# A change to a kernel

A Trainium2 kernel in Tile for eight cores. Each change is traced through the code before it is run; then its result is given, and at the end why.

## The inputs

From the reference program:

~~~python
kernel_name = 'mk_xattn_ffn_d2_seqx_r4_316195'
~~~

The reference program's inputs, by name, type and shape, before any split over the cores:

~~~text
x: bfloat16 [16, 112, 256]
ctx_1024: bfloat16 [16, 375, 256]
L0_xattn_Wq: bfloat16 [256, 256]
L0_xattn_bq: bfloat16 [256]
L0_xattn_Wk: bfloat16 [256, 256]
L0_xattn_bk: bfloat16 [256]
L0_xattn_Wv: bfloat16 [256, 256]
L0_xattn_bv: bfloat16 [256]
L0_xattn_Wo: bfloat16 [256, 256]
L0_xattn_bo: bfloat16 [256]
L0_ffn_classifier_weight: bfloat16 [40, 256]
L0_ffn_e_score_correction_bias: bfloat16 [40]
L0_ffn_gate_up_proj: bfloat16 [40, 256, 256]
L0_ffn_down_proj: bfloat16 [32, 256, 128]
L1_xattn_Wq: bfloat16 [256, 256]
L1_xattn_bq: bfloat16 [256]
L1_xattn_Wk: bfloat16 [256, 256]
L1_xattn_bk: bfloat16 [256]
L1_xattn_Wv: bfloat16 [256, 256]
L1_xattn_bv: bfloat16 [256]
L1_xattn_Wp: bfloat16 [256, 256]
L1_xattn_bp: bfloat16 [256]
L1_ffn_w_gate: bfloat16 [704, 256]
L1_ffn_w_up: bfloat16 [704, 256]
L1_ffn_w_down: bfloat16 [256, 704]
~~~

## The kernel

This version passes the check below. Parts that the changes do not touch are left out, as marked.

~~~python
from concourse import bass, mybir
AF = mybir.ActivationFunctionType
OP = mybir.AluOpType
AX = mybir.AxisListType
BF = mybir.dt.bfloat16
F16 = mybir.dt.float16
F32 = mybir.dt.float32
F32R = mybir.dt.float32r
I32 = mybir.dt.int32
NT = 112
H = 256
NC = 384
# ... lines 13 to 21 left out
def kernel(tc, ins, outs):
    nc = tc.nc
    V, S, G, T = nc.vector, nc.scalar, nc.gpsimd, nc.tensor
    out = outs[0]
    with (
        tc.sbuf_pool(name="cst", bufs=1) as cst,
        tc.sbuf_pool(name="wk", bufs=2) as wk,
        tc.sbuf_pool(name="wk3", bufs=2) as wk3,
        tc.tile_pool(name="ps_s", bufs=2, space=bass.MemoryType.PSUM) as ps_s,
        tc.tile_pool(name="ps_o", bufs=1, space=bass.MemoryType.PSUM) as ps_o,
        tc.tile_pool(name="ps_g", bufs=3, space=bass.MemoryType.PSUM) as ps_g,
        tc.tile_pool(name="ps_w", bufs=1, space=bass.MemoryType.PSUM) as ps_w,
        tc.tile_pool(name="ps_a", bufs=1, space=bass.MemoryType.PSUM) as ps_a,
    ):
        def ps(pool, dt=F32):
            n = 512 if dt in (F32, F32R) else 1024
            return pool.tile([128, n], dt, tag="t", name="ps")
        onesf = cst.tile([128, 128], F32, name="onesf")
        G.memset(onesf[:], 1.0)
        identf = cst.tile([128, 128], F32, name="identf")
        G.affine_select(out=identf[:], in_=onesf[:], compare_op=OP.is_equal, fill=0.0, base=0,
                        pattern=[[-1, 128]], channel_multiplier=1)
        ident = cst.tile([128, 128], F16, name="ident")
        V.tensor_copy(out=ident[:], in_=identf[:])
        identb = cst.tile([128, 128], BF, name="identb")
        V.tensor_copy(out=identb[:], in_=identf[:])
        mhalf = cst.tile([128, 1], F32, name="mhalf")
        V.memset(mhalf[:], -0.5)
        ma = cst.tile([128, 1], F32, name="ma")
        mb = cst.tile([128, 1], F32, name="mb")
        cmask = cst.tile([128, 1], F32, name="cmask")
        G.affine_select(out=ma[:], in_=onesf[:, 0:1], compare_op=OP.is_ge, fill=0.0, base=111,
                        pattern=[[0, 1]], channel_multiplier=-1)
        G.affine_select(out=mb[:], in_=onesf[:, 0:1], compare_op=OP.is_ge, fill=0.0, base=-121,
                        pattern=[[0, 1]], channel_multiplier=1)
        V.tensor_tensor(out=cmask[:], in0=ma[:], in1=mb[:], op=OP.add)
        pidx = cst.tile([128, 1], I32, name="pidx")
        G.iota(pidx[:], pattern=[[0, 1]], base=0, channel_multiplier=1)
        pand = cst.tile([128, 1], I32, name="pand")
        V.tensor_single_scalar(out=pand[:], in_=pidx[:], scalar=16, op=OP.bitwise_and)
        pf = cst.tile([128, 1], F32, name="pf")
        V.tensor_copy(out=pf[:], in_=pand[:])
        qmask = cst.tile([128, 2, 2], F32, name="qmask")
        for L, sc in ((0, 0.25), (1, -0.25)):
            last_const = V.tensor_scalar(out=qmask[:, L, 1:2], in0=pf[:], scalar1=sc / 16.0, scalar2=None, op0=OP.mult)
            V.tensor_scalar(out=qmask[:, L, 0:1], in0=pf[:], scalar1=-sc / 16.0, scalar2=sc, op0=OP.mult, op1=OP.add)
        selc = cst.tile([128, 32], F32, name="selc")
        G.tensor_tensor(out=selc[:], in0=identf[:, 0:32], in1=identf[:, 32:64], op=OP.add)
        sel = cst.tile([128, 32], F16, name="sel")
        G.tensor_copy(out=sel[:], in_=selc[:])
        x_in = []
        for b in range(2):
            t = cst.tile([NT, H], BF, name=f"xin{b}")
            nc.scalar.dma_start(out=t[:], in_=ins["x"][b])
            x_in.append(t)
        ctxT = cst.tile([128, 2, 2, NC], BF, name="ctxT")
        def ld_ctx(b):
            c = ins["ctx_1024"][b]
            nc.sync.dma_start_transpose(out=ctxT[:, :, b, 0:368], in_=c[0:368, :])
            nc.sync.dma_start_transpose(out=ctxT[:, :, b, 368:384], in_=c[359:375, :])
        wqT, wkT, woT = {}, {}, {}
        wvT = cst.tile([128, 2, 512], BF, name="wvT")
        def ld_w(dst, name):
            nc.sync.dma_start_transpose(out=dst, in_=ins[name][:, :])
        for L in range(2):
            wqT[L] = cst.tile([128, 2, H], BF, name=f"wqT{L}")
            wkT[L] = cst.tile([128, 2, H], BF, name=f"wkT{L}")
            woT[L] = cst.tile([128, 2, H], BF, name=f"woT{L}")
        p0, p1 = "L0_xattn_", "L1_xattn_"
        wnat = {}
        for n in (p0 + "Wk", p0 + "Wq", p0 + "Wv", p1 + "Wv", p0 + "Wo"):
            t = cst.tile([128, 2, H], BF, name="n_" + n)
            q = nc.scalar if n in (p0 + "Wk", p0 + "Wq") else nc.sync
            q.dma_start(out=t[:], in_=ins[n].rearrange("(a p) h -> p a h", p=128))
            wnat[n] = t
            if n == p0 + "Wq":
                ld_ctx(0)
        ld_ctx(1)
        wcn = cst.tile([40, H], BF, name="wcn")
        nc.sync.dma_start(out=wcn[:], in_=ins["L0_ffn_classifier_weight"][:, :])
        wcT = cst.tile([128, 2, 40], BF, name="wcT")
        fw_n = cst.tile([88, 2, H], BF, name="fw_n")
        fw_d = cst.tile([128, 176], BF, name="fw_d")
        def ld_ffn():
            nc.sync.dma_start(out=fw_n[:, 0, :], in_=ins["L1_ffn_w_gate"][:, :])
            nc.sync.dma_start(out=fw_n[:, 1, :], in_=ins["L1_ffn_w_up"][:, :])
            for q in range(4):
                nc.sync.dma_start(out=fw_d[q * 32:(q + 1) * 32, :], in_=ins["L1_ffn_w_down"][:, q * 176:(q + 1) * 176])
        ld_ffn()
        bcol = cst.tile([128, 4, 2], BF, name="bcol")
        bqc = cst.tile([128, 4, 2], F32, name="bqc")
        bob = cst.tile([NT, 2, H], BF, name="bob")
        bof = [cst.tile([NT, H], F32, name=f"bof{L}") for L in range(2)]
        ebias = cst.tile([NT, 40], BF, name="ebias")
        def ld_bias():
            for i, n in enumerate((p0 + "bq", p0 + "bv", p1 + "bq", p1 + "bv")):
                G.dma_start(out=bcol[:, i, :], in_=ins[n].rearrange("(m p) -> p m", p=128))
            for i, n in enumerate((p0 + "bo", p1 + "bp")):
                G.dma_start(out=bob[:, i, :],
                                    in_=ins[n].rearrange("(o h) -> o h", o=1).broadcast_to([NT, H]))
            G.dma_start(
                out=ebias[:],
# ... lines 124 to 129 stand in the diff
                T.matmul(p[:NT, :H], bcol[:, 2 * L + 1, m:m + 1].broadcast_to([128, NT]), woT[L][:, m, :],
                         start=m == 0, stop=m == 1)
            V.tensor_tensor(out=bof[L][:], in0=p[:NT, :H], in1=bob[:, L, :], op=OP.add)
        gu = ins["L0_ffn_gate_up_proj"].rearrange("e i h -> (e i) h")
        dn = ins["L0_ffn_down_proj"].rearrange("e h i -> (e h) i")
        wgu, wdn = [], []
        for g in range(8):
            t = cst.tile([128, 2, 1024], BF, name=f"wgu{g}")
            nc.sync.dma_start_transpose(out=t[:], in_=gu[g * 1024:(g + 1) * 1024, :])
            wgu.append(t)
            t = cst.tile([128, 1, 1024], BF, name=f"wdn{g}")
            nc.sync.dma_start_transpose(out=t[:], in_=dn[g * 1024:(g + 1) * 1024, :])
            wdn.append(t)
            if g == 1:
                ld_w(wkT[1][:], p1 + "Wk")
                ld_w(wqT[1][:], p1 + "Wq")
                ld_w(woT[1][:], p1 + "Wp")
        kT = {}
        vt = {}
        e_t = {}
        for L in range(2):
            for b in range(2):
                kT[L, b] = cst.tile([128, 2, NC], F32R if L == 0 else F16, name=f"kT{L}{b}")
        for b in range(2):
            v = cst.tile([128, 3, 32, 17], F16, name=f"v{b}")
            V.memset(v[:, 0:2, :, 16:17], 1.0)
            V.tensor_copy(out=v[:, 2, :, 16], in_=cmask[:].broadcast_to([128, 32]))
            vt[b] = v
        for b in range(2):
            t = cst.tile([128, 2, 12 * 224 + 16], BF, name=f"e{b}")
            G.memset(t[:, :, 12 * 224:], 0.0)
            e_t[b] = t
        whl = [cst.tile([NT, 128], F16, name=f"whl{b}") for b in range(2)]
        for b in range(2):
            V.memset(whl[b][:, 64:128], 0.0)
        def layernorm(x, sx, hl):
            st = wk.tile([NT, 6], F32, name="st" + sx, bufs=1)
            mv = wk.tile([NT, 2], F32, name="mv" + sx, bufs=1)
            rs = wk.tile([NT, 2], F32, name="rs" + sx, bufs=1)
            V.bn_stats(out=st[:], in_=x[:])
            V.bn_aggr(out=mv[:], in_=st[:])
            V.tensor_scalar(out=rs[:, 0:1], in0=mv[:, 1:2], scalar1=1e-5, scalar2=None, op0=OP.add)
            G.tensor_tensor(out=rs[:, 1:2], in0=rs[:, 0:1], in1=mhalf[:NT, :], op=OP.pow)
            xn = wk.tile([NT, H], F32, name="xn" + sx, bufs=1)
            xh = wk.tile([NT, 2, H], F16, name="xh" + sx, bufs=1)
            def norm(o):
                V.tensor_scalar(out=o, in0=x[:], scalar1=mv[:, 0:1], scalar2=rs[:, 1:2],
                                op0=OP.subtract, op1=OP.mult)
            if hl:
                norm(xh[:, 0, :])
            norm(xn[:])
            if hl:
                V.tensor_tensor(out=xh[:, 1, :], in0=xn[:], in1=xh[:, 0, :], op=OP.subtract)
            return xn, xh
        def transposed(src, pool, dt=F16, nb=4, dst=None):
            p = ps(pool, dt)
            for i in range(nb):
# ... lines 187 to 232 stand in the diff
                o = pq[:, m * NT:(m + 1) * NT]
                for i in range(4):
                    T.matmul(o, wqT[L][:, i % 2, m * 128:(m + 1) * 128], xT[:, i * NT:(i + 1) * NT],
                             start=i == 0, stop=i == 3)
            for m in range(2):
                qi = V.scalar_tensor_tensor(
                    out=qp[:, m], in0=pq[:, m * NT:(m + 1) * NT].unsqueeze(1).broadcast_to([128, 2, NT]),
# ... lines 240 to 246 stand in the diff
            def av(jp):
                for m in range(2):
                    for h in range(4 * jp, 4 * jp + 4):
                        j, par = h // 2, h % 2
                        hd = m * 8 + h
                        for k in range(3):
# ... lines 253 to 258 stand in the diff
                    sp = {j: ps(pools[(ci + jp) % 2] if pools else pool) for j in js}
                    for i, (m, k) in enumerate(combo):
                        for j in js:
                            T.matmul(sp[j][:, i * 224:(i + 1) * 224],
                                     kT[L, b][32 * j:32 * j + 32, m, k * 128:(k + 1) * 128],
                                     qp[32 * j:32 * j + 32, m].rearrange("p a c -> p (a c)"),
                                     start=True, stop=True, tile_position=(32 * j, 0))
                    for j in js:
                        m0, k0 = combo[0]
                        if m0 == combo[1][0]:
                            dst = ev[m0][:, j, 0:2, :]
                        else:
                            c0 = (j * 3 + 2) * 224
# ... lines 272 to 281 stand in the diff
            rz = wk.tile([NT, 16], F32, name="rz")
            V.reciprocal(out=rz[:], in_=pov[:, :, 16])
            on = wk.tile([NT, H], F32, name="on")
            oh = wk.tile([NT, 2, H], F16, name="oh")
            V.tensor_tensor(out=on[:].rearrange("p (h d) -> p h d", d=16), in0=pov[:, :, 0:16],
# ... lines 287 to 371 stand in the diff
                return t.rearrange("p (a c) -> p a c", c=16)
            am = pool.tile([P, nb], F32, name="fq_am" + sx)
            V.tensor_reduce(out=am[:], in_=b3(src), axis=AX.X, op=OP.max, apply_absolute_value=True)
            sc = pool.tile([P, nb], F32, name="fq_sc" + sx)
            V.tensor_scalar(out=sc[:], in0=am[:], scalar1=TIE / 6.0, scalar2=1e-12, op0=OP.mult, op1=OP.max)
            iv = pool.tile([P, nb], F32, name="fq_iv" + sx)
            V.reciprocal(out=iv[:], in_=sc[:])
            y = pool.tile([P, n], F32, name="fq_y" + sx)
            M.tensor_tensor(out=b3(y[:]), in0=b3(src), in1=iv[:].unsqueeze(2).broadcast_to([P, nb, 16]), op=OP.mult)
            u = pool.tile([P, n], F32, name="fq_u" + sx)
            S.activation(out=u[:], in_=y[:], func=AF.Abs, scale=MAGIC)
            V.scalar_tensor_tensor(out=y[:], in0=u[:], scalar=1.25 * MAGIC, in1=y[:], op0=OP.max, op1=OP.add)
            V.scalar_tensor_tensor(out=y[:], in0=u[:], scalar=1.25 * MAGIC, in1=y[:], op0=OP.max, op1=OP.subtract)
            V.tensor_scalar(out=sc[:], in0=am[:], scalar1=-1.0 / 6.0, scalar2=-1e-12, op0=OP.mult, op1=OP.min)
            M.tensor_tensor(out=b3(dst), in0=b3(y[:]), in1=sc[:].unsqueeze(2).broadcast_to([P, nb, 16]), op=OP.mult)
        wmine = cst.tile([128, 544], BF, name="wmine")
        wall = cst.tile([128, 8, 544], BF, name="wall")
        fT = [wall[:, :, u * 176:(u + 1) * 176].bitcast(F16).rearrange("p r (k c) -> p k r c", k=2) for u in range(2)]
# ... lines 390 to 413 stand in the diff
                (recv,) = cc.sems
                cc.remote_dma_broadcast_einops(wall[:], wmine[:], remote_sem=recv, repeat="R p f -> S p R f")
# ... lines 416 to 427 stand in the diff
                pp = []
                for wT_ in fT:
                    p = ps(pools[c])
                    for k in range(2):
                        T.matmul(p[:NT, :352], xT[:, k * NT:(k + 1) * NT], wT_[:, k, c * 4:(c + 1) * 4, :],
                                 start=k == 0, stop=k == 1)
                    pp.append(p)
                sg = wk.tile([NT, 352], F32, name="fsg")
                S.activation(out=sg[:], in_=pp[0][:NT, :352], func=AF.Tanh, scale=0.5)
                h = wk.tile([NT, 352], F32, name="fh")
                V.scalar_tensor_tensor(out=sg[:], in0=sg[:], scalar=1.0, in1=pp[0][:NT, :352],
                                       op0=OP.add, op1=OP.mult)
# ... lines 440 to 493 stand in the diff
            (recv,) = cc.sems
            cc.remote_dma_broadcast_einops(every, mine[:].rearrange("p a h -> p (a h)"), remote_sem=recv,
                                           repeat="R p f -> S p R f")
            cc.wait_inc(recv, 16, acquire=[every])
        ov = out.rearrange("(r b) t h -> t r b h", b=2)
        ev = every.rearrange("p r (b h) -> p r b h", b=2)
        nc.sync.dma_start(out=ov, in_=ev)
~~~

## The check

Each version is built for the chip and then run in the instruction-level simulator with its race detector on. The run must end, and the outputs must be finite and agree with the reference within bounds. A version can fail by a data race, a semaphore race, a deadlock, NaN or inf, wrong values, a read of memory that it has not written, or a refusal by the build. The simulator fills memory that was never written with NaN and refuses most reads of bytes that still belong to an earlier tile. Tile gives a tile its slot at its first write; tiles of one tag take their slots in the order in which the code first writes them, while other ready work may be reordered; a deadlock over slots is found when the kernel is built.

## Change 1, to the kernel above

~~~diff
--- before.py
+++ after.py
@@ -124,6 +124,10 @@
                 in_=ins["L0_ffn_e_score_correction_bias"].rearrange("(o h) -> o h", o=1).broadcast_to([NT, 40]),
             )
             V.tensor_copy(out=bqc[:], in_=bcol[:])
+        def bias_loads():
+            yield 0, 0.1
+            ld_bias()
+            yield 0, 0
         def out_bias(L, pool):
             p = ps(pool)
             for m in range(2):
@@ -187,46 +191,123 @@
                 T.transpose(p[:, i * NT:(i + 1) * NT], src[:, i * 128:(i + 1) * 128],
                             (ident if dt == F16 else identb)[:NT, :NT])
             V.tensor_copy(out=dst[:, 0:nb * NT], in_=p[:, 0:nb * NT])
-        def pe_w(name, dst, eng):
-            p = ps(ps_g, BF)
+        class Interleaver:
+            def __init__(self):
+                self.t, self.done, self.streams = 0.0, {}, []
+            def add(self, prio, gen):
+                self.streams.append([prio, len(self.streams), gen, 0.0, None])
+            def run(self):
+                while self.streams:
+                    self.streams.sort(key=lambda x: x[:2])
+                    soonest, pick = None, None
+                    for st in self.streams:
+                        ready = st[3]
+                        if st[4] is not None:
+                            if st[4] not in self.done:
+                                continue
+                            ready = max(ready, self.done[st[4]])
+                        if ready <= self.t:
+                            pick = st
+                            break
+                        if soonest is None or ready < soonest:
+                            soonest = ready
+                    if pick is None:
+                        assert soonest is not None
+                        self.t = soonest
+                        continue
+                    pick[4] = None
+                    try:
+                        r = next(pick[2])
+                    except StopIteration:
+                        self.streams.remove(pick)
+                        continue
+                    if r[0] == "need":
+                        pick[4] = r[1]
+                        continue
+                    self.t += r[0]
+                    pick[3] = self.t + r[1]
+                    for key, d in r[2] if len(r) > 2 else ():
+                        self.done[key] = self.t + d
+        def pe_w(name, dst, eng, pool):
+            p = ps(pool, BF)
             pv = p[:, 0:512].rearrange("p (k r) -> p k r", k=2)
             for k in range(2):
                 for a in range(2):
                     T.transpose(pv[:, k, a * 128:(a + 1) * 128], wnat[name][:, a, k * 128:(k + 1) * 128], identb[:])
             eng(out=dst, in_=pv)
-        def pe_wc():
+        def kv_tile(L, b, m, pool, eng):
+            p = ps(pool)
+            for k in range(2):
+                T.matmul(p[:, :NC], wkT[L][:, k, m * 128:(m + 1) * 128], ctxT[:, k, b, :],
+                         start=k == 0, stop=k == 1)
+            eng(out=kT[L, b][:, m, :], in_=p[:, :NC])
+        def v_tile(b, blk, pool, on_act):
+            p = ps(pool)
+            for k in range(2):
+                T.matmul(p[:], ctxT[:, k, b, blk * 128:(blk + 1) * 128], wvT[:, k, :],
+                         start=k == 0, stop=k == 1)
+            src, dst = p[:].rearrange("p (h d) -> p h d", d=16), vt[b][:, blk, :, 0:16]
+            if blk == 2 and on_act:
+                S.activation(out=dst, in_=src, func=AF.Copy, scale=cmask[:])
+            elif blk == 2:
+                V.tensor_scalar(out=dst, in0=src, scalar1=cmask[:], scalar2=None, op0=OP.mult)
+            elif on_act:
+                S.copy(out=dst, in_=src)
+            else:
+                V.tensor_copy(out=dst, in_=src)
+        def setup0():
+            yield 0, 4.9
+            pe_w(p0 + "Wk", wkT[0][:], S.copy, ps_s)
+            yield 0.45, 0.0
+            pe_w(p0 + "Wq", wqT[0][:], V.tensor_copy, ps_s)
+            yield 0.45, 0.5, [("wq", 0.7)]
+            for m in range(2):
+                kv_tile(0, 0, m, ps_s, S.copy)
+                yield 0.7, 0.0, [(("k", 0, 0), 0.7)]
+            pe_w(p0 + "Wv", wvT[:, :, 0:256], V.tensor_copy, ps_w)
+            pe_w(p1 + "Wv", wvT[:, :, 256:512], S.copy, ps_a)
+            yield 0.9, 0.8
+            for blk in range(3):
+                v_tile(0, blk, ps_s, False)
+                yield 0.8, 0.0, [(("v", 0), 0.8)]
+            pe_w(p0 + "Wo", woT[0][:], V.tensor_copy, ps_w)
+            yield 0.4, 0.6
+            out_bias(0, ps_w)
+            yield 0.3, 0.0, [("wo", 0.8)]
+        def setup1():
+            yield "need", ("v", 0)
+            for m in range(2):
+                kv_tile(0, 1, m, ps_w, V.tensor_copy)
+                yield 0.5, 0.6, [(("k", 0, 1), 0.7)]
             p = ps(ps_w, BF)
             for k in range(2):
                 T.transpose(p[:, k * 40:(k + 1) * 40], wcn[:, k * 128:(k + 1) * 128], identb[:40, :40])
             V.tensor_copy(out=wcT[:].rearrange("p k e -> p (k e)"), in_=p[:, 0:80])
-        def kv_proj(L, b, pool, eng):
-            for m in range(2):
-                p = ps(pool)
-                for k in range(2):
-                    T.matmul(p[:, :NC], wkT[L][:, k, m * 128:(m + 1) * 128], ctxT[:, k, b, :],
-                             start=k == 0, stop=k == 1)
-                eng(out=kT[L, b][:, m, :], in_=p[:, :NC])
-                yield
-        def v_proj(b, pool):
+            yield 0.1, 0.3, [("wc", 0.3)]
             for blk in range(3):
-                p = ps(pool)
-                for k in range(2):
-                    T.matmul(p[:], ctxT[:, k, b, blk * 128:(blk + 1) * 128], wvT[:, k, :],
-                             start=k == 0, stop=k == 1)
-                src = p[:].rearrange("p (h d) -> p h d", d=16)
-                if blk == 2 and b == 1:
-                    V.tensor_scalar(out=vt[b][:, blk, :, 0:16], in0=src, scalar1=cmask[:], scalar2=None, op0=OP.mult)
-                elif blk == 2:
-                    S.activation(out=vt[b][:, blk, :, 0:16], in_=src, func=AF.Copy, scale=cmask[:])
-                else:
-                    V.tensor_copy(out=vt[b][:, blk, :, 0:16], in_=src)
-                yield
-        q_done = {}
+                v_tile(1, blk, ps_w, False)
+                yield 0.6, 0.8, [(("v", 1), 0.8)]
+        def setup2():
+            yield "need", "wo"
+            yield "need", ("v", 1)
+            yield 0, 0.5
+            for b in range(2):
+                for m in range(2):
+                    kv_tile(1, b, m, ps_w, V.tensor_copy)
+                    yield 0.5, 0.8, [(("k", 1, b), 0.7)]
+            out_bias(1, ps_w)
+            yield 0.3, 1.0
+            yield from ffn_weights()
         def attention(L, b, x, x_new, pool, pool_o, pools=None):
+            if L == 1:
+                yield "need", ("x2", b)
+            slack = 1.6 if (L, b) in ((0, 1), (1, 0)) else 1.0
             xn, xh = layernorm(x, f"a{b}", True)
-            yield
+            yield 0, (3.2 + 3.4 * (L == 0)) * slack
+            yield "need", "wq"
             xT = wk.tile([128, 4 * NT], F16, name="xT")
             transposed(xh[:].rearrange("p a h -> p (a h)"), pool, dst=xT)
+            yield 0.25, 0.7 * slack
             qp = wk.tile([128, 2, 2, NT], F32R if L == 0 else F16, name=f"qp{L}")
             pq = ps(pool)
             for m in range(2):
@@ -240,7 +321,8 @@
                     scalar=bqc[:, 2 * L, m:m + 1], in1=qmask[:, L, :].unsqueeze(2).broadcast_to([128, 2, NT]),
                     op0=OP.add, op1=OP.mult)
             q_done[L, b] = qi
-            yield
+            yield 0.45, 1.1 * slack, [(("q", L, b), 1.0)]
+            yield "need", ("k", L, b)
             e = e_t[b][:].bitcast(F16) if L == 0 else e_t[b][:]
             ev = [e[:, m, 0:12 * 224].rearrange("p (j k c) -> p j k c", j=4, k=3) for m in range(2)]
             po = ps(pool_o)
@@ -253,6 +335,7 @@
                             off = (j * 3 + k) * 224 + par * NT
                             T.matmul(po[:, hd * 17:(hd + 1) * 17], e[:, m, off:off + 128],
                                      vt[b][:, k, L * 16 + hd, :], start=k == 0, stop=k == 2)
+            wide = pools is not None or pool is ps_g
             for jp in (1, 0):
                 js = (2 * jp, 2 * jp + 1)
                 for ci, combo in enumerate((((0, 0), (0, 1)), ((1, 0), (1, 1)), ((0, 2), (1, 2)))):
@@ -272,10 +355,13 @@
                             dst = e[:, :, c0:c0 + 224]
                         S.activation(out=dst, in_=sp[j][:, 0:448].rearrange("p (k c) -> p k c", c=224),
                                      func=AF.Exp, bias=-SHIFT[L])
+                    yield 0.25, (0.7 if wide else 1.3) * slack
                     if jp == 0 and ci == 1:
+                        yield "need", ("v", b)
                         av(1)
+                        yield 0.75, 0.0
+            yield 0, 1.0 * slack
             av(0)
-            yield
             xb = wk.tile([NT, H], F32, name="xb")
             G.tensor_tensor(out=xb[:], in0=x[:], in1=bof[L][:], op=OP.add)
             pov = po[:NT, 0:272].rearrange("p (h d) -> p h d", d=17)
@@ -287,85 +373,119 @@
                             in1=rz[:].unsqueeze(2).broadcast_to([NT, 16, 16]), op=OP.mult)
             S.copy(out=oh[:, 0, :], in_=on[:])
             V.tensor_tensor(out=oh[:, 1, :], in0=on[:], in1=oh[:, 0, :], op=OP.subtract)
+            yield 0.75, 2.2 * slack
+            yield "need", "wo"
             oT = wk.tile([128, 4 * NT], F16, name="oT")
             transposed(oh[:].rearrange("p a h -> p (a h)"), pool, dst=oT)
+            yield 0.25, 0.7 * slack
             pw = ps(pool)
             for i in range(4):
                 T.matmul(pw[:NT, :H], oT[:, i * NT:(i + 1) * NT], woT[L][:, i % 2, :], start=i == 0, stop=i == 3)
             V.tensor_tensor(out=x_new[:], in0=pw[:NT, :H], in1=xb[:], op=OP.add)
-            yield
+            yield 0.5, 0.0, [(("x1" if L == 0 else "x3", b), 0.7)]
         anchors = []
-        def moe(b, x, x_new):
-            with tc.high_priority():
-                xn, xh = layernorm(x, "m", True)
-                xT = wk.tile([128, 4 * NT], F16, name="mxT")
-                transposed(xh[:].rearrange("p a h -> p (a h)"), ps_w, dst=xT)
-                pl = ps(ps_w)
-                for i in range(4):
-                    T.matmul(pl[:NT, :40], xT[:, i * NT:(i + 1) * NT], wcT[:, i % 2, :], start=i == 0, stop=i == 3)
-                lg = pl[:NT, 0:40]
-                sm = wk.tile([NT, 8], F32, name="sm")
-                V.tensor_reduce(out=sm[:, 0:1], in_=lg, axis=AX.X, op=OP.max, negate=True)
-                ex = wk.tile([NT, 40], F32, name="ex")
-                S.activation(out=ex[:], in_=lg, func=AF.Exp, bias=sm[:, 0:1], accum_out=sm[:, 1:2])
-                V.reciprocal(out=sm[:, 2:3], in_=sm[:, 1:2])
-                bs = wk.tile([NT, 40], F32, name="bs")
-                V.scalar_tensor_tensor(out=bs[:], in0=ex[:], scalar=sm[:, 2:3], in1=ebias[:], op0=OP.mult, op1=OP.add)
-                m8 = wk.tile([NT, 8], F32, name="m8")
-                V.max(out=m8[:], in_=bs[:])
-                V.memset(m8[:, 6:8], -3e38)
-                mr = wk.tile([NT, 40], F32, name="mr")
-                V.match_replace(out=mr[:], in_to_replace=m8[:], in_values=bs[:], imm_value=-1e30)
-                V.tensor_scalar(out=ex[:], in0=ex[:], scalar1=sm[:, 2:3], scalar2=1.25, op0=OP.mult, op1=OP.mult)
-                w = wk.tile([NT, 40], F32, name="w")
-                V.scalar_tensor_tensor(out=w[:], in0=mr[:], scalar=-1e29, in1=ex[:], op0=OP.is_le, op1=OP.mult)
-                V.tensor_copy(out=whl[b][:, 0:32], in_=w[:, 0:32])
-                V.tensor_tensor(out=whl[b][:, 32:64], in0=w[:, 0:32], in1=whl[b][:, 0:32], op=OP.subtract)
-                V.tensor_reduce(out=sm[:, 3:4], in_=w[:, 32:40], axis=AX.X, op=OP.add)
-                V.tensor_scalar(out=sm[:, 3:4], in0=sm[:, 3:4], scalar1=2.0, scalar2=None, op0=OP.mult)
-                pt = ps(ps_w, F16)
-                T.transpose(pt[:, :NT], whl[b][:], ident[:NT, :NT])
-                wT = wk.tile([128, NT], F16, name="wT")
-                V.tensor_copy(out=wT[:], in_=pt[:, :NT])
-                base = wk.tile([NT, H], F32, name="base")
-                V.scalar_tensor_tensor(out=base[:], in0=xn[:], scalar=sm[:, 3:4], in1=x[:], op0=OP.mult, op1=OP.add)
-            yield
-            acc = ps(ps_a)
-            pend = None
-            def down(g, hh, hl):
+        gate, mx, q_done = {}, {}, {}
+        def gating(b, x):
+            yield "need", ("x1", b)
+            slack = 1.0 if b == 0 else 1.5
+            xn, xh = layernorm(x, "m", True)
+            yield 0, 3.2 * slack
+            yield "need", "wc"
+            xT = wk.tile([128, 4 * NT], F16, name="mxT")
+            transposed(xh[:].rearrange("p a h -> p (a h)"), ps_s, dst=xT)
+            mx[b] = xT
+            yield 0.25, 0.6, [(("mxT", b), 0.6)]
+            pl = ps(ps_s)
+            for i in range(4):
+                T.matmul(pl[:NT, :40], xT[:, i * NT:(i + 1) * NT], wcT[:, i % 2, :], start=i == 0, stop=i == 3)
+            lg = pl[:NT, 0:40]
+            sm = wk.tile([NT, 8], F32, name="sm")
+            V.tensor_reduce(out=sm[:, 0:1], in_=lg, axis=AX.X, op=OP.max, negate=True)
+            ex = wk.tile([NT, 40], F32, name="ex")
+            S.activation(out=ex[:], in_=lg, func=AF.Exp, bias=sm[:, 0:1], accum_out=sm[:, 1:2])
+            V.reciprocal(out=sm[:, 2:3], in_=sm[:, 1:2])
+            bs = wk.tile([NT, 40], F32, name="bs")
+            V.scalar_tensor_tensor(out=bs[:], in0=ex[:], scalar=sm[:, 2:3], in1=ebias[:], op0=OP.mult, op1=OP.add)
+            m8 = wk.tile([NT, 8], F32, name="m8")
+            V.max(out=m8[:], in_=bs[:])
+            V.memset(m8[:, 6:8], -3e38)
+            mr = wk.tile([NT, 40], F32, name="mr")
+            V.match_replace(out=mr[:], in_to_replace=m8[:], in_values=bs[:], imm_value=-1e30)
+            V.tensor_scalar(out=ex[:], in0=ex[:], scalar1=sm[:, 2:3], scalar2=1.25, op0=OP.mult, op1=OP.mult)
+            w = wk.tile([NT, 40], F32, name="w")
+            V.scalar_tensor_tensor(out=w[:], in0=mr[:], scalar=-1e29, in1=ex[:], op0=OP.is_le, op1=OP.mult)
+            V.tensor_copy(out=whl[b][:, 0:32], in_=w[:, 0:32])
+            V.tensor_tensor(out=whl[b][:, 32:64], in0=w[:, 0:32], in1=whl[b][:, 0:32], op=OP.subtract)
+            V.tensor_reduce(out=sm[:, 3:4], in_=w[:, 32:40], axis=AX.X, op=OP.add)
+            V.tensor_scalar(out=sm[:, 3:4], in0=sm[:, 3:4], scalar1=2.0, scalar2=None, op0=OP.mult)
+            yield 0.15, 3.5 * slack
+            pt = ps(ps_s, F16)
+            T.transpose(pt[:, :NT], whl[b][:], ident[:NT, :NT])
+            wT = wk.tile([128, NT], F16, name="wT")
+            V.tensor_copy(out=wT[:], in_=pt[:, :NT])
+            base = wk.tile([NT, H], F32, name="base")
+            V.scalar_tensor_tensor(out=base[:], in0=xn[:], scalar=sm[:, 3:4], in1=x[:], op0=OP.mult, op1=OP.add)
+            gate[b] = (xT, wT, base)
+            yield 0.06, 0.0, [(("wT", b), 0.3)]
+        def moe(x_new):
+            acc = {}
+            n = 4 * NT
+            gu, act = {}, {}
+            def weight(i):
+                b, g = divmod(i, 8)
+                pw = ps(ps_w)
                 for e in range(4):
-                    for i, t in enumerate((hh, hl)):
-                        T.matmul(acc[:NT, :H], t[:, e * NT:(e + 1) * NT], wdn[g][:, 0, e * 256:(e + 1) * 256],
-                                 start=g == 0 and e == 0 and i == 0, stop=g == 7 and e == 3 and i == 1)
-            for g in range(8):
-                pg, pu, pw = ps(ps_g), ps(ps_g), ps(ps_w)
-                for u, p in ((0, pg), (1, pu)):
-                    for e in range(4):
-                        c = e * 256 + u * 128
-                        for i in range(4):
-                            T.matmul(p[:, e * NT:(e + 1) * NT], wgu[g][:, i % 2, c:c + 128],
-                                     xT[:, i * NT:(i + 1) * NT], start=i == 0, stop=i == 3)
+                    c = g * 4 + e
+                    T.matmul(pw[:, e * NT:(e + 1) * NT], sel[:, c:c + 1].broadcast_to([128, 128]), gate[b][1][:],
+                             start=True, stop=True)
+                h = gu.pop(i)
+                V.tensor_tensor(out=h[:], in0=h[:], in1=pw[:, :n], op=OP.mult)
+                hh = wk3.tile([128, n], F16, name="hh", bufs=3)
+                S.copy(out=hh[:], in_=h[:])
+                hl = wk3.tile([128, n], F16, name="hl", bufs=3)
+                anchors.append(G.tensor_tensor(out=hl[:], in0=h[:], in1=hh[:], op=OP.subtract))
+                act[i] = (hh, hl)
+            def down(i):
+                b, g = divmod(i, 8)
+                if g == 0:
+                    acc[b] = ps(ps_a)
                 for e in range(4):
-                    T.matmul(pw[:, e * NT:(e + 1) * NT], sel[:, g * 4 + e:g * 4 + e + 1].broadcast_to([128, 128]), wT[:], start=True, stop=True)
-                n = 4 * NT
-                sg = wk3.tile([128, n], F32, name="sg")
-                S.activation(out=sg[:], in_=pg[:, :n], func=AF.Tanh, scale=0.5)
-                t0 = wk3.tile([128, n], F32, name="t0")
-                V.scalar_tensor_tensor(out=t0[:], in0=sg[:], scalar=1.0, in1=pg[:, :n], op0=OP.add, op1=OP.mult)
-                V.tensor_tensor(out=t0[:], in0=t0[:], in1=pu[:, :n], op=OP.mult)
-                h = wk3.tile([128, n], F32, name="h")
-                V.tensor_tensor(out=h[:], in0=t0[:], in1=pw[:, :n], op=OP.mult)
-                hh = wk3.tile([128, n], F16, name="hh")
-                S.copy(out=hh[:], in_=h[:])
-                hl = wk3.tile([128, n], F16, name="hl")
-                anchors.append(G.tensor_tensor(out=hl[:], in0=h[:], in1=hh[:], op=OP.subtract))
-                if pend:
-                    down(*pend)
-                pend = (g, hh, hl)
-                yield
-            down(*pend)
-            V.tensor_tensor(out=x_new[:], in0=acc[:NT, :H], in1=base[:], op=OP.add)
-            yield
+                    for k, t in enumerate(act[i]):
+                        T.matmul(acc[b][:NT, :H], t[:, e * NT:(e + 1) * NT], wdn[g][:, 0, e * 256:(e + 1) * 256],
+                                 start=g == 0 and e == 0 and k == 0, stop=g == 7 and e == 3 and k == 1)
+                del act[i]
+                if g == 7:
+                    V.tensor_tensor(out=x_new[b][:], in0=acc[b][:NT, :H], in1=gate[b][2][:], op=OP.add)
+                    return [(("x2", b), 0.7)]
+                return []
+            for i in range(18):
+                b, g = divmod(i, 8)
+                if i < 16:
+                    if g == 0:
+                        yield "need", ("mxT", b)
+                    pp = [ps(ps_g), ps(ps_g)]
+                    for u, p in enumerate(pp):
+                        for e in range(4):
+                            c = e * 256 + u * 128
+                            for k in range(4):
+                                T.matmul(p[:, e * NT:(e + 1) * NT], wgu[g][:, k % 2, c:c + 128],
+                                         mx[b][:, k * NT:(k + 1) * NT], start=k == 0, stop=k == 3)
+                            if u == 0 and e == 3:
+                                sg = wk3.tile([128, n], F32, name="sg")
+                                S.activation(out=sg[:], in_=p[:, :n], func=AF.Tanh, scale=0.5)
+                            if e % 2:
+                                yield 0.46, 0.0
+                    t0 = wk3.tile([128, n], F32, name="t0", bufs=3)
+                    V.scalar_tensor_tensor(out=t0[:], in0=sg[:], scalar=1.0, in1=pp[0][:, :n], op0=OP.add, op1=OP.mult)
+                    V.tensor_tensor(out=t0[:], in0=t0[:], in1=pp[1][:, :n], op=OP.mult)
+                    gu[i] = t0
+                if 1 <= i < 17:
+                    if (i - 1) % 8 == 0:
+                        yield "need", ("wT", (i - 1) // 8)
+                    weight(i - 1)
+                    yield 0.23, (0.0 if i < 16 else 2.0), [(("h", i - 1), 2.0)]
+                if i >= 2:
+                    yield 1.05, 0.0, down(i - 2)
         def fq(src, dst, P, nb, pool, M, sx):
             n = nb * 16
             def b3(t):
@@ -390,24 +510,27 @@
         fdT = wall[:, :, 352:544].rearrange("p r (c h) -> p c r h", c=6)
         def ffn_weights():
             qn = cst.tile([88, 2, H], F16, name="qn")
+            qd = cst.tile([128, 176], BF, name="qd")
             fq(fw_n[:].rearrange("p a h -> p (a h)"), qn[:].rearrange("p a h -> p (a h)"), 88, 32, wk, G, "w")
-            qd = cst.tile([128, 176], BF, name="qd")
             fq(fw_d[:], qd[:], 128, 11, wk, G, "w")
             dn_ = cst.tile([32, 768], BF, name="qdn")
             G.memset(dn_[:, FF:768], 0.0)
             for q in range(4):
                 (V.tensor_copy if q % 2 else G.tensor_copy)(out=dn_[:, q * 176:(q + 1) * 176],
                                                             in_=qd[q * 32:(q + 1) * 32, :])
+            yield 0, 8.0
             p = ps(ps_w, F16)
             for u in range(2):
                 for k in range(2):
                     c = (u * 2 + k) * 88
                     T.transpose(p[:, c:c + 88], qn[:, u, k * 128:(k + 1) * 128], ident[:88, :88])
             V.tensor_copy(out=wmine[:, 0:352].bitcast(F16), in_=p[:, 0:352])
+            yield 0.3, 0.5
             p = ps(ps_w, BF)
             for c in range(6):
                 T.transpose(p[:, c * 32:(c + 1) * 32], dn_[:, c * 128:(c + 1) * 128], identb[:32, :32])
             V.tensor_copy(out=wmine[:, 352:544], in_=p[:, 0:192])
+            yield 0.2, 1.0, [("wmine", 1.0)]
         def ffn_gather():
             G.tensor_copy(out=wall[:, 0, 0:1], in_=wdn[7][:, 0, 0:1])
             with tc.collective(replica_groups=[list(range(8))], shared_outs=[wall[:]], sems=1) as cc:
@@ -416,12 +539,15 @@
                 cc.wait_inc(recv, 16, acquire=[wall[:]])
         mine = cst.tile([NT, 2, H], BF, name="mine")
         def ffn(b, x, pools):
+            yield "need", ("x3", b)
+            slack = 1.5 if b == 0 else 1.0
             xn, _ = layernorm(x, "f", False)
             xq = wk.tile([NT, H], F16, name="xq")
             fq(xn[:], xq[:], NT, 16, wk, V, "f")
+            yield 0, 5.2 * slack
             xT = wk.tile([128, 2 * NT], F16, name="fxT")
             transposed(xq[:], ps_s, nb=2, dst=xT)
-            yield
+            yield 0.12, 0.5 * slack
             hq = wk.tile([NT, 768], BF, name="hq")
             V.memset(hq[:, FF:768], 0.0)
             for c in range(2):
@@ -440,54 +566,40 @@
                 V.scalar_tensor_tensor(out=h[:], in0=sg[:], scalar=0.5, in1=pp[1][:NT, :352],
                                        op0=OP.mult, op1=OP.mult)
                 fq(h[:], hq[:, c * 352:(c + 1) * 352], NT, 22, wk, V, "f")
-            yield
+                yield 0.75, 2.0 * (slack - 1.0)
+            yield 0, 8.0 * slack
             hT = wk.tile([128, 6 * NT], BF, name="hT")
             transposed(hq[:], ps_s, dt=BF, nb=6, dst=hT)
+            yield 0.4, 0.7 * slack
             pd = ps(ps_s)
             for k in range(6):
                 T.matmul(pd[:NT, :H], hT[:, k * NT:(k + 1) * NT], fdT[:, k, :], start=k == 0, stop=k == 5)
             V.tensor_tensor(out=mine[:, b, :], in0=pd[:NT, :H], in1=x[:], op=OP.add)
-            yield
-        def run(*gens):
-            gens = list(gens)
-            while gens:
-                for g in list(gens):
-                    try:
-                        next(g)
-                    except StopIteration:
-                        gens.remove(g)
+            yield 0.7, 0.0
         xs = {(i, b): cst.tile([NT, H], F32, name=f"x{i}{b}") for i in range(1, 4) for b in range(2)}
-        a0 = [attention(0, 0, x_in[0], xs[1, 0], ps_g, ps_o), attention(0, 1, x_in[1], xs[1, 1], ps_s, ps_a)]
-        with tc.issue_after(last_const.ins):
-            for g in a0:
-                next(g)
-        ld_bias()
-        pe_w(p0 + "Wk", wkT[0][:], S.copy)
-        pe_w(p0 + "Wq", wqT[0][:], V.tensor_copy)
-        run(kv_proj(0, 0, ps_g, S.copy))
-        next(a0[0])
-        pe_w(p0 + "Wv", wvT[:, :, 0:256], V.tensor_copy)
-        pe_w(p1 + "Wv", wvT[:, :, 256:512], S.copy)
-        run(v_proj(0, ps_s))
-        pe_w(p0 + "Wo", woT[0][:], V.tensor_copy)
-        out_bias(0, ps_w)
-        run(a0[0])
-        run(kv_proj(0, 1, ps_s, V.tensor_copy))
-        run(v_proj(1, ps_s))
-        run(kv_proj(1, 0, ps_w, V.tensor_copy), kv_proj(1, 1, ps_w, V.tensor_copy))
-        pe_wc()
-        out_bias(1, ps_w)
-        with tc.issue_after(q_done[0, 0].ins):
-            ffn_weights()
-        run(a0[1])
-        run(moe(0, xs[1, 0], xs[2, 0]))
-        with tc.issue_after(anchors[3].ins):
-            ffn_gather()
-        run(attention(1, 0, xs[2, 0], xs[3, 0], ps_s, ps_o))
-        run(moe(1, xs[1, 1], xs[2, 1]))
-        run(ffn(0, xs[3, 0], (ps_s, ps_s)))
-        run(attention(1, 1, xs[2, 1], xs[3, 1], ps_s, ps_o, (ps_s, ps_g)))
-        run(ffn(1, xs[3, 1], (ps_s, ps_g)))
+        def gather():
+            yield "need", "wmine"
+            yield "need", ("h", 3)
+            with tc.issue_after(anchors[3].ins):
+                ffn_gather()
+            yield 0, 0
+        il = Interleaver()
+        il.add(0, attention(0, 0, x_in[0], xs[1, 0], ps_g, ps_o))
+        il.add(1, setup0())
+        il.add(1.2, bias_loads())
+        il.add(2, gating(0, xs[1, 0]))
+        il.add(3, attention(0, 1, x_in[1], xs[1, 1], ps_s, ps_a))
+        il.add(3.5, setup1())
+        il.add(4, gating(1, xs[1, 1]))
+        il.add(5, setup2())
+        il.add(5.5, gather())
+        il.add(6, attention(1, 1, xs[2, 1], xs[3, 1], ps_s, ps_o, (ps_s, ps_g)))
+        il.add(7, attention(1, 0, xs[2, 0], xs[3, 0], ps_s, ps_o))
+        il.add(8, ffn(1, xs[3, 1], (ps_s, ps_g)))
+        il.add(9, ffn(0, xs[3, 0], (ps_s, ps_s)))
+        il.add(10, moe([xs[2, 0], xs[2, 1]]))
+        with tc.manual_schedule(engines={mybir.EngineType.PE}):
+            il.run()
         every_t = cst.tile([NT, 8, 2 * H], BF, name="every")
         every = every_t[:]
         with tc.collective(replica_groups=[list(range(8))], shared_outs=[every], sems=1) as cc:
~~~

### Trace

1. Inventory, in diff order.
   - `bias_loads` wraps `ld_bias`.
   - `Interleaver` replaces round-robin `run`. It keeps a virtual clock, priorities and `done` keys.
   - `pe_w`, `kv_tile`, `v_tile`, `setup0/1/2` regroup the projections over `ps_s`, `ps_w`, `ps_a`.
   - `attention` gains many yields and "need" keys. `po = ps(pool_o)` now lives across them.
   - `gating` is split from `moe` and uses `ps_s`. `moe` runs both batches; `acc[b]` is in `ps_a`, `pp` in `ps_g`, `pw` in `ps_w`, and `t0`, `hh`, `hl` get bufs=3.
   - `ffn_weights`, `ffn` and `gather` become streams.
   - `tc.manual_schedule(engines={PE})` wraps `il.run()`, so TensorE keeps the traced order.

2. Are `bqc` and `bob` written before they are read? `bias_loads` is ready at 0.1 and `setup0` at 4.9. The loads are traced first, so this closes.

3. Do consumers get traced before producers? The clock has to be run. At t=0, A00 (attention(0,0), slack 1.0) is ready at 6.6, `setup0` at 4.9, and A01 (attention(0,1), slack 1.6) at 6.6*1.6=10.56.
   - 4.9: `setup0` does Wk (t=5.35) and Wq (5.80), ready 6.3, wq done 6.5.
   - 6.3: k tile m=0, t=7.0. A00 transposes, t=7.25, ready 7.95. k tile m=1, t=7.95. A00 does q, t=8.40, ready 9.5.
   - 8.40: both Wv transposes, t=9.3, ready 10.1. 9.5: A00 scores 1, t=9.75.
   - 10.1: v block 0, t=10.9. A00 scores 2, 11.15. Block 1, 11.95. A00 scores 3, 12.2. Block 2, 13.0. A00 scores 4, 13.25, ready 13.95.
   - 13.25: Wo, 13.65. A01 transposes, 13.90, ready 15.02. `setup1` k m=0, 14.40. A00 scores 5, 14.65, ready 15.35. `out_bias(0)`, 14.95.

4. `xb` reads `bof[L]` ahead of `yield "need", "wo"`. Is it early? `out_bias(0)` is traced by 14.95 and A00's `av(0)` block comes at 18.2 (next step), so the order holds for batch 0. `("v", 0)` is set after one block only, but all three blocks are traced by 13.0, before A00 reads any. Closed.

5. `("v", 1)` is posted at +0.8, exactly when `setup1` is ready again, and A01 (priority 3) beats `setup1` (3.5). Would `av(1)` read unwritten blocks of `vt[1]`?
   - 15.0: `setup1` k m=1, t=15.5. A00 `av(1)`, 16.25. Scores 6, 16.5, ready 17.2.
   - 16.5: A01 q, t=16.95, ready 16.95+1.76=18.71. `setup1` wc, 17.05.
   - 17.2: A00 pauses to 18.2. 17.35: `setup1` v block 0, 17.95.
   - 18.2: A00 `av(0)`, 18.95, ready 21.15. A01 scores 1, 19.20, ready 19.20+1.3*1.6=21.28.
   - 19.20: v block 1, 19.8. 20.6: v block 2, 21.2.
   A01 is still in its first scores then, so all of `vt[1]` is traced before its `av(1)`. Both key tiles were traced by 15.5. Closed by timing.

6. `ps_a` has bufs=1. Users: one `pe_w` (closed in its block), A01's `po`, and `acc[b]` in `moe`. A01's `po` is first written in `av(1)` and is live until `pov` is read after `av(0)`. Can `down(0)` fall in between? The clock continues.
   - 21.2: A00 oT, 21.45, ready 22.15. A01 scores 2, 21.7, ready 23.78. 22.15: A00 ends, t=22.65, `("x1", 0)` at 23.35.
   - 22.65: `setup2` k tile, 23.15. 23.35: `gating(0)` layernorm, ready 26.55.
   - 23.78: A01 scores 3, 24.03, ready 26.11. `setup2` tiles at 24.03 and 25.33, leaving t=25.83.
   - 26.11: A01 scores 4, 26.36, ready 28.44. 26.55: `gating(0)` writes `mxT`, 26.8, key 27.4. `setup2` tile, 27.3.
   - 27.4: gating logits, 27.55, ready 31.05. `moe` i=0: 28.01, 28.47.
   - 28.47: A01 scores 5, 28.72, ready 30.80. `out_bias(1)`, 29.02. `moe`: 29.48, 29.94; i=1: 30.40. `ffn_weights` starts (no time), `moe` 30.86.
   - 30.86: A01 `av(1)`, t=31.61: `po` takes the sole `ps_a` slot.
   - `gating(0)` writes `wT`, 31.67, key 31.97. A01 scores 6, 31.92, ready 34.00.
   - `moe` i=1: 32.38, 32.84, `weight(0)`, 33.07. i=2: 33.53, 33.99, 34.45.
   - 34.45: A01 hits `yield 0, 1.0 * slack`, ready 36.05.
   - `moe`: 34.91, `weight(1)`, 35.14. Then `if i >= 2: yield 1.05, 0.0, down(i - 2)` evaluates `down(0)` at 35.14.
   A01's `av(0)` is not ready until 36.05, so `down(0)` is traced first.

7. Consequence on TensorE. `down(0)` does `acc[b] = ps(ps_a)` and its first matmul needs the slot that `po` holds. That slot frees only after `rz` and `on` read `pov`, which need the matmuls of `av(0)`. Those stand behind `down(0)` in the fixed PE order. The Trainium skill's TensorE page states that MATMULs start and complete in program order, so hardware offers no way past either. The cycle is closed: `down(0)` on `po`'s release, release on `av(0)`, `av(0)` on `down(0)`.

8. Is the result sensitive to the near tie at 33.99 against 34.00? If A01 were taken at 33.99, it would be ready at 35.59, still after 35.14. The tie at 7.95 adds 0.7 to 7.25 on both sides, so it is exact. The order stands.

9. Remaining places.
   - `ps_g`: three slots, two held per `moe` trip; the third serves the next `pp[0]`, and the next `pp[1]` waits on VectorE work that depends only on earlier matmuls. Closed.
   - `ps_w` and `ps_s` tiles are written and read within one block. Closed.
   - `t0`: at most two live of three. `hh`/`hl`: trips i-1 and i-2 live, two of three. Closed.
   - `mxT`, `wT`, `base`: one per batch, two slots. Closed.
   - GpSimd operands (`hl`, `xb`) are all in SBUF. Closed.

10. Forecast. The reads that depend on posted keys are ordered by the clock. The one-slot pool `ps_a` is not: `acc[0]` is opened between the two halves of A01's accumulation under a fixed TensorE order. It depends on no run timing, since the clock is computed while the kernel is traced, so a slot deadlock at build time is expected ahead of any numeric result.

Verdict before the run: it deadlocks (chance of passing: 7 in 100).

### Result

The version deadlocked.

~~~text
concourse.bass_interp.DeadlockException: Deadlock detected!
Tile ps_838 (needed by I-839, InstMatmult from kernel.py::454) is waiting for a slot of tag 't' of pool 'ps_a' (bufs=1); all of that tag's slots are held by ps_502.
If the tiles on a line above must be live at the same time, raise bufs= for their tag or give some of them another tag.
Core 0, ins I-840, InstMatmult from kernel.py::454 deadlocked waiting for instruction I-839, InstMatmult from kernel.py::454 to start in instruction I-840
Core 0, ins I-841, InstMatmult from kernel.py::454 deadlocked waiting for instruction I-840, InstMatmult from kernel.py::454 to start in instruction I-841
Core 0, ins I-847, InstMatmult from kernel.py::336 deadlocked waiting for instruction I-846, InstMatmult from kernel.py::454 to start in instruction I-847
Core 0, ins I-848, InstMatmult from kernel.py::336 deadlocked waiting for instruction I-847, InstMatmult from kernel.py::336 to start in instruction I-848
Core 0, ins I-849, InstMatmult from kernel.py::336 deadlocked waiting for instruction I-848, InstMatmult from kernels/tile_own_d
~~~

## Trying a fix

Steps 6 and 7 found this: ps_502 is the `po` of `attention(0, 1, ...)`, ps_838 is `acc[0]`, and I-839 is `down(0)`'s first matmul. The accumulator needs another bank: `ps_o` is idle then. `attention(1, 1, ...)` takes `ps_a`, so it cannot meet `attention(1, 0, ...)` in `ps_o`.

~~~diff
--- before.py
+++ after.py
@@ -589,10 +589,10 @@
         il.add(1.2, bias_loads())
         il.add(2, gating(0, xs[1, 0]))
-        il.add(3, attention(0, 1, x_in[1], xs[1, 1], ps_s, ps_a))
+        il.add(3, attention(0, 1, x_in[1], xs[1, 1], ps_s, ps_o))
         il.add(3.5, setup1())
         il.add(4, gating(1, xs[1, 1]))
         il.add(5, setup2())
         il.add(5.5, gather())
-        il.add(6, attention(1, 1, xs[2, 1], xs[3, 1], ps_s, ps_o, (ps_s, ps_g)))
+        il.add(6, attention(1, 1, xs[2, 1], xs[3, 1], ps_s, ps_a, (ps_s, ps_g)))
         il.add(7, attention(1, 0, xs[2, 0], xs[3, 0], ps_s, ps_o))
         il.add(8, ffn(1, xs[3, 1], (ps_s, ps_g)))
~~~

The virtual clock and the bank total of eight stay the same. In `ps_o`, batch 0 is read at 18.2 and batch 1 opens at 30.86; `attention(1, 0, ...)` opens only after `down(7)`. In `ps_a`, key `("x2", 1)` follows the last read of `acc[1]`. The remaining risk is a second fault in the later streams or the collectives, which the deadlock hid. Chance of passing: 82 in 100.

The patched version passed the check.

The run confirms that no slot deadlock, race or wrong value remains in the check; the patched version was not run on a chip. The patch cures the fault without a new key in the interleaver. It gives up separate banks for the `po` of attention (0,0) and (0,1), so their accumulations cannot overlap. No key keeps these two apart in `ps_o`: only the clock does. A key that (0,0) posts after `on` and that (0,1) needs before `av(1)` would mend that. Keys do hold (1,0) back: `down(7)` comes after `moe` has needed `("mxT", 1)`, which follows `("x1", 1)`. No run tested the first changed line without the second, so the need for the second is not proven.

## Why change 1 failed

The deciding rule is that a tag with one buffer admits no second tile until the first tile's last access is done, and under a `tc.manual_schedule` that lists TensorE, where the second tile's first write is on TensorE, that access must not be, or depend on, a matmul traced after that first write. It comes from `bufs=1` of `ps_a` and the fixed TensorE order. Before the change, `run(a0[1])` stood ahead of `run(moe(0, xs[1, 0], xs[2, 0]))`, so the whole accumulation was traced before `moe` opened `acc`.

On a chip. The build stops while the instructions are being ordered, so no program exists and nothing reaches a chip.

The trace in hindsight. The forecast was right, by the true cause. Steps 6 and 7 decided it, and the message bears them out. Step 8 rightly tests the near tie: either pick leaves `av(0)` after `down(0)`. The recounts of steps 4 and 5 and the `hh`/`hl` count of step 9 hold. The cause rested on no left-out line or guess. The failing result settles only the `ps_a` doubt. The patched version, which keeps the same traced order, settles that the early-posted keys `("v", b)` and the `ps_g` and `ps_w` rotation do not fail there. The trace named no second fault, and none showed.

To carry over. When a change fixes an engine's order and interleaves streams by a computed clock, look at each first write on that engine that must wait for a slot, whatever the tag's `bufs=`. No access that must finish before that slot is released may be, or depend on, an instruction traced later on the same engine.
